# A change to a kernel

A Trainium2 kernel in raw Bass. Each change is traced through the code before it is run; then its result is given, and at the end why.

## The inputs

From the reference program:

~~~python
kernel_name = 'mk_lm_tower_d1_tok_ids1024_r4_288a64'
~~~

The reference program's inputs, by name, type and shape:

~~~text
x: int32 [4, 1024]
L0_tok_w1: float32 [64, 16]
L0_tok_b1: float32 [64]
L0_tok_w2: float32 [64, 64]
L0_tok_b2: float32 [64]
L0_tok_w3: float32 [64, 64]
L0_tok_b3: float32 [64]
L0_tok_wo: float32 [256, 64]
L0_tok_bo: float32 [256]
L0_tok_impulse_scale: float32 []
L0_attn_rms_mix_w: float32 [256]
L0_attn_rms_ffn_w: float32 [256]
L0_attn_Wg: float32 [256, 256]
L0_attn_bg: float32 [256]
L0_attn_Wv: float32 [256, 256]
L0_attn_bv: float32 [256]
L0_attn_Wd: float32 [256, 256]
L0_attn_bd: float32 [256]
L0_attn_W_gate: float32 [768, 256]
L0_attn_W_up: float32 [768, 256]
L0_attn_W_out: float32 [256, 768]
L0_ffn_w1: float32 [256, 1024]
L0_ffn_b1: float32 [1024]
L0_ffn_w2: float32 [1024, 256]
L0_ffn_b2: float32 [256]
~~~

## The kernel

This version passes the check below. Parts that the changes do not touch are left out, as marked.

~~~python
from contextlib import ExitStack
import concourse.bass as bass
from concourse import mybir
F32 = mybir.dt.float32
F32R = mybir.dt.float32r
I32 = mybir.dt.int32
I16 = mybir.dt.int16
ALU = mybir.AluOpType
ACT = mybir.ActivationFunctionType
P = 128
CH = 512
NT = CH // P
BITS = 16
HID = 64
D = 256
KD = D // P
TWO_PI = 6.283185
TURNS = 30.0 / 6.283185307179586
ROUND = 12582912.0
QUANT = 256.0
SEG = 64
LN_EPS, RMS_EPS = 1e-5, 1e-6
RA = 3
RG = 3
RM = 2
EARLY = 3
LATE = ((), (3,), (), (4,), (5,), ())
ACT_GRID = ((), (3,), (4,), (5,), (6,), (7,), ())
ACT_OPERAND = ((), (0,), (1, 2), (3,), (4,), (5,), ())
def tower(nc, ids, ids_rows, w1, w2, w3, wo, bo, impulse, vectors, w_gvd, w_gu, w_out, f_w1, f_w2, f_b2,
          out):
    NTOK = ids.shape[0]
    NCH = NTOK // CH
    NPAIR = NCH // 2
    FS = w_out.shape[0] // P
    FF = f_w2.shape[0] // P
    NG = 3 * KD
    assert NCH % 2 == 0 and NCH >= 6
    REST = EARLY + sum(len(v) for v in LATE)
    with ExitStack() as ctx:
        def sb(name, shape, dt=F32):
            return ctx.enter_context(nc.sbuf_tensor(name, shape, dt))
        def sem(name):
            return ctx.enter_context(nc.semaphore(name))
        arena = sb("arena", [P, 18432])
        place = {}
# ... lines 47 to 59 left out
        gvd = place["gvd"].rearrange("p (g k n) -> p g k n", g=3, k=KD)
# ... lines 61 to 66 left out
        st_gvd = place["gvd"][:, 0:1536]
        st_gu = place["grid"]
        st_out = arena[:, 9728:9728 + 1536]
        st_w1 = place["mag"]
        st_w2 = place["pos"]
        assert used == 18432 and 512 + 4096 + 2048 + 3072 == 9728
        bits_i = arena[0:2 * BITS, 0:2048].bitcast(I32)
        bits_f = arena[0:2 * BITS, 0:2048].rearrange("p (j n) -> p j n", n=CH)
        sines = arena[:, 2048:4096].rearrange("p (j n) -> p j n", n=CH)
        turns = place["h3"].rearrange("p (j n) -> p j n", n=CH)
        whole = place["gvd"][:, 1536:2560].rearrange("p (b n) -> p b n", n=CH)
        wt1, wt2, wt3 = (place["gvd"][:, 2560 + n * P:2560 + (n + 1) * P] for n in range(3))
        wt1 = wt1[0:2 * BITS]
        sines3 = sb("sines3", [P, NPAIR, CH])
        xt = [sb(f"xt_{s}", [P, KD, CH], F32R) for s in ("a_hi", "a_lo", "b_hi", "b_lo")]
# ... lines 82 to 86 left out
            return [sb(f"{name}_{s}", [P, blocks, width], F32R) for s in ("hi", "lo")]
        wgvd, wgu, wout = pair("wgvd", KD, 3 * D), pair("wgu", KD, 2 * FS * P), pair("wout", FS, D)
        wf1, wf2 = pair("wf1", KD, FF * P), pair("wf2", FF, D)
        wemb = sb("wemb", [P, D])
        b2t = sb("b2t", [P, D])
        ident = sb("ident", [P, P])
        vecs = sb("vecs", [P, 3 + 5 * KD + FF])
        bias_t = vecs[:, 0:3]
        norm_w = vecs[:, 3:3 + 2 * KD].rearrange("p (n k) -> p n k", n=2)
        gvd_b = vecs[:, 3 + 2 * KD:3 + 5 * KD].rearrange("p (g k) -> p g k", g=3)
        f1_b = vecs[:, 3 + 5 * KD:]
        ids_r = place["gvd"][:, 2944:2944 + NCH * NT].bitcast(I32)
        imp = sb("imp", [P, 1])
        act_s = sb("act_s", [P, NCH * NT])
        shift = sb("shift", [2 * BITS, 1], I32)
        ones_i = sb("ones_i", [2 * BITS, 1], I32)
        bitmask = sb("bitmask", [2 * BITS, 1], I32)
# ... lines 104 to 118 left out
        bank = [ctx.enter_context(nc.psum_tensor(f"bank{n}", [P, CH], F32)) for n in range(8)]
        mmb = bank[0:4]
        trb = bank[4:6]
        rowb = bank[6:8]
        loads = {n: sem(f"load_{n}") for n in ("tok", "small", "gvd", "gu", "out", "w1", "w2")}
        s_const = sem("const_ready")
        s_mask = sem("mask_ready")
        s_bits = sem("bits_ready")
        s_tok_mm = sem("tok_mm")
        s_tok_t = sem("tok_turns")
        s_tok_k = sem("tok_whole")
        s_tok_r = sem("tok_reduced")
        s_tok_y = sem("tok_sine")
        s_whi = sem("weights_hi")
        s_wsc = sem("weights_scaled")
        s_wlo_v = sem("weights_lo_vector")
        s_wlo_p = sem("weights_lo_pool")
        K = {}
# ... lines 137 to 167 left out
        stored = stage("stored", 16)
        def wait(eng, what, c, n, behind=0):
            s, per = what
            value = (c - behind) * per + n
            if isinstance(c, int):
                if value > 0:
                    eng.wait_ge(s, value)
            else:
                eng.wait_ge(s, value)
# ... lines 177 to 179 left out
        USES = FF10 + FF
        assert USES % len(mmb) == 0
        def bank_free(eng, i, first, use):
# ... lines 183 to 209 left out
            else:
                wait(eng, pos_rdy, c, use - FF10 + 1)
        def iterations(eng, body):
            body(0, 0, 0)
            between_first(eng)
            body(1, 1, 0)
            with eng.Fori(0, NPAIR - 1) as r:
                body(2 * r + 2, 2, r + 1)
                body(2 * r + 3, 3, r + 1)
            body(NCH, NCH, NPAIR)
            body(NCH + 1, NCH + 1, NPAIR)
        def between_first(eng):
            late[eng]()
        late = {}
        def active(first, looped_offset):
            return 0 <= first - looped_offset < NCH
        block = ctx.enter_context(nc.Block())
        @block.sync
        def _(sp):
            tok, small = loads["tok"], loads["small"]
            by_pair = ids.rearrange("(j g n) -> g j n", g=2, n=CH)
            for g in range(2):
                dst = bits_i[g * BITS:(g + 1) * BITS, :].rearrange("p (j n) -> p j n", n=CH)
                sp.dma_start(dst, by_pair[g].partition_broadcast(BITS)).then_inc(tok, 16)
            sp.wait_ge(s_const, 3)
            for g in range(2):
                c0, c1 = g * HID, (g + 1) * HID
                sp.dma_start(wt1[g * BITS:(g + 1) * BITS, c0:c1], w1).then_inc(tok, 16)
                sp.dma_start(wt2[c0:c1, c0:c1], w2).then_inc(tok, 16)
                sp.dma_start(wt3[c0:c1, c0:c1], w3).then_inc(tok, 16)
            sp.dma_start(vecs[:], vectors).then_inc(tok, 16)
            sp.dma_start(ids_r, ids_rows).then_inc(small, 16)
            sp.dma_start(imp[:], impulse.partition_broadcast(P)).then_inc(small, 16)
            sp.dma_start(b2t[:], f_b2.partition_broadcast(P)).then_inc(stored[0], 16)
            sp.dma_start(wemb[0:HID, :], wo).then_inc(small, 16)
            sp.dma_start(wemb[HID:HID + 1, :], bo.rearrange("(o d) -> o d", o=1)).then_inc(small, 16)
            for name, dst, src in (("gvd", st_gvd, w_gvd), ("gu", st_gu, w_gu), ("out", st_out, w_out),
                                   ("w1", st_w1, f_w1), ("w2", st_w2, f_w2)):
                src = src.rearrange("(k p) n -> p k n", p=P)
                sp.dma_start(dst.rearrange("p (k n) -> p k n", k=src.shape[1]), src).then_inc(loads[name], 16)
            o = out.rearrange("(c t p) d -> c p t d", t=NT, p=P)
            def body(i, first, pair_):
                if active(first, 2):
                    wait(sp, y_rdy, i - 2, 2)
                    sp.dma_start(o[i - 2], h3[:, first % 2]).then_inc(stored[0], 16)
            late[sp] = lambda: None
            iterations(sp, body)
            sp.wait_ge(stored[0], 16 * (NCH + 1))
        NTOKLOAD, NSMALL = 16 * (2 + 2 * 3 + 1), 16 * 4
        @block.gpsimd
        def _(pool):
            nc.gpsimd.memset(wt1[:], 0.0).then_inc(s_const, 1)
            nc.gpsimd.memset(wt2[:], 0.0).then_inc(s_const, 1)
            nc.gpsimd.memset(wt3[:], 0.0).then_inc(s_const, 1)
            nc.gpsimd.iota(shift[:], pattern=[[0, 1]], base=0, channel_multiplier=1).then_inc(s_const, 1)
            nc.gpsimd.memset(ones_i[:], 1).then_inc(s_const, 1)
            nc.gpsimd.memset(ident[:], 0.0).then_inc(s_const, 1)
            pool.wait_ge(s_const, 6)
            nc.gpsimd.affine_select(out=ident[:], in_=ident[:], compare_op=ALU.not_equal, fill=1.0, base=0,
                                    pattern=[[-1, P]], channel_multiplier=1).then_inc(s_const, 1)
            nc.gpsimd.memset(expo[:], -0.5).then_inc(s_const, 1)
            nc.gpsimd.memset(quarter[:], -0.25).then_inc(s_const, 1)
            pool.wait_ge(s_const, 9)
            nc.gpsimd.memset(x3[HID:HID + 1, :], 1.0).then_inc(s_const, 1)
            def setup_late():
                n = 0
                for name, stg, (hi, lo), scale, order in (("out", st_out, wout, 0.5, 0), ("w1", st_w1, wf1, QUANT, 1),
                                                          ("w2", st_w2, wf2, None, 2)):
                    flat = lambda v: v[:].rearrange("p k n -> p (k n)")
                    pool.wait_ge(s_whi, 3 + order)
                    if scale is not None:
                        nc.gpsimd.tensor_scalar(stg, stg, scale, 0.0, ALU.mult, ALU.add).then_inc(s_wsc, 1)
                        n += 1
                        pool.wait_ge(s_wsc, n)
                    nc.gpsimd.tensor_tensor(flat(lo), stg, flat(hi).bitcast(F32), ALU.subtract).then_inc(s_wlo_p, 1)
            late[pool] = setup_late
            def decay(c, k):
                wait(pool, gvd_th, c, 3 * k + 3)
                apart(pool)
                nc.gpsimd.tensor_scalar(dec_t[:, k], dec_t[:, k], 0.499, 0.5, ALU.mult,
# ... lines 290 to 298 left out
            def body(i, first, pair_):
                if active(first, 1):
                    swiglu_lo(i - 1, 0)
                if active(first, 2):
                    difference(i - 2, EARLY)
                if active(first, 0):
                    wait(pool, mv_rdy, i, 1)
                    apart(pool)
                    nc.gpsimd.tensor_scalar(nmean[:], mv[:, :, 0], -1.0, 0.0, ALU.mult, ALU.add)
                    nc.gpsimd.tensor_scalar(pin[:, 0:NT], mv[:, :, 1], 1.0, LN_EPS, ALU.mult, ALU.add)
                    nc.gpsimd.tensor_scalar(pin[:, NT:], mv[:, :, 1], 1.0 + RMS_EPS, RMS_EPS * LN_EPS, ALU.mult,
                                            ALU.add).then_inc(ln1_step[0], 1)
                    wait(pool, ln1_step, i, 1)
                    nc.gpsimd.tensor_tensor(scales[:], pin[:], expo[:, 0:2 * NT], ALU.pow).then_inc(ln1_rdy[0], 1)
                for f in range(1, FS):
                    if active(first, 1):
                        swiglu_lo(i - 1, f)
                    if active(first, 2) and EARLY + f < FF:
                        difference(i - 2, EARLY + f)
                    if f == FS - 1 and active(first, 0):
                        wait(pool, ln1_rdy, i, 1)
                        wait(pool, h_rdy, i, 1)
                        wait(pool, x2_rdy, i, 2, behind=1)
                        apart(pool)
                        for t in range(NT):
                            ins = nc.gpsimd.tensor_scalar(x[:, t], h[:, t], nmean[:, t:t + 1], scales[:, t:t + 1],
                                                          ALU.add, ALU.mult)
                        ins.then_inc(x_rdy[0], 1)
                if active(first, 0):
                    decay(i, 0)
                if active(first, 1):
                    wait(pool, mv3_rdy, i - 1, 1)
                    apart(pool)
                    nc.gpsimd.tensor_scalar(pin3[:], mv3[:, :, 1], 1.0, LN_EPS, ALU.mult, ALU.add).then_inc(ln3_step[0], 1)
                    wait(pool, ln3_step, i - 1, 1)
                    nc.gpsimd.tensor_tensor(rstd3[:], pin3[:], expo[:, 0:NT], ALU.pow).then_inc(ln3_rdy[0], 1)
                if active(first, 0):
                    decay(i, 1)
                if active(first, 1):
                    difference(i - 1, 0)
                if active(first, 0):
                    wait(pool, sq_rdy, i, 1)
                    apart(pool)
                    nc.gpsimd.tensor_scalar(pin2[:], ss[:], 1.0 / D, RMS_EPS, ALU.mult, ALU.add).then_inc(r2_step[0], 1)
                    wait(pool, r2_step, i, 1)
                    nc.gpsimd.tensor_tensor(r2[:], pin2[:], expo[:, 0:NT], ALU.pow).then_inc(r2_rdy[0], 1)
                if active(first, 1):
                    difference(i - 1, 1)
                if active(first, 0):
                    wait(pool, xn2_rdy, i, 1)
                    nc.gpsimd.tensor_tensor(place["x2"], place["x2"], place["h"], ALU.add).then_inc(hx_rdy[0], 1)
                if active(first, 1):
                    for b in range(2, EARLY):
                        difference(i - 1, b)
            iterations(pool, body)
        @block.tensor
        def _(pe):
            pe.wait_ge(loads["tok"], NTOKLOAD)
            for layer, w in enumerate((wt1, wt2, wt3)):
                for j in range(NPAIR):
                    if layer == 0:
                        pe.wait_ge(s_bits, 1)
                        src = bits_f[:, j]
                    else:
                        pe.wait_ge(s_tok_y, (layer - 1) * NPAIR + j + 1)
                        pe.wait_ge(s_tok_t, (layer - 1) * NPAIR + j + 1)
                        src = sines[:, j]
# ... lines 366 to 410 left out
            def body(i, first, pair_):
                if active(first, 0):
                    if first == 0:
                        pe.wait_ge(loads["small"], NSMALL)
                        pe.wait_ge(s_const, 10)
                    wait(pe, h3_rdy, i - 1, 2, behind=1)
                    embed(i)
                if active(first, 1):
# ... lines 419 to 424 left out
                    for f in range(FS):
                        gate_up(i, first, f)
                        if f == 2:
                            if first == 1:
                                pe.wait_ge(s_wlo_p, 1)
                            if active(first, 0):
                                wait(pe, h_rdy, i, 1)
                            else:
# ... lines 433 to 441 left out
                if active(first, 0):
# ... lines 443 to 447 left out
                    for n in range(NG):
                        use = GVD0 + n
                        bank_free(pe, i, first, use)
                        col = (n % 3 * KD + n // 3) * P
                        product(mmb[use % 4][:], wgvd, slice(col, col + P), xta).then_inc(gvd_mm[0], 1)
                if active(first, 2):
                    wait(pe, ffn_rdy, i - 2, FF)
                    down(i, first, 0)
                    down(i, first, 1)
                if active(first, 1):
# ... lines 458 to 461 left out
                if active(first, 1):
                    wait(pe, t4_hi, i - 1, KD)
                    wait(pe, t4_lo, i - 1, KD)
                    if first == 1:
                        pe.wait_ge(s_wlo_p, 3)
                if active(first, 0):
                    wait(pe, scan_rdy, i, KD)
                    for half in range(2):
# ... lines 470 to 481 left out
                    if b == FF - 2 and active(first, 0):
                        wait(pe, xn2_rdy, i, 1)
                        to_columns(xn, t3_mm)
            late[pe] = lambda: None
            iterations(pe, body)
        @block.scalar
        def _(act):
            for layer in range(3):
                for j in range(NPAIR):
                    act.wait_ge(s_tok_r, layer * NPAIR + j + 1)
                    dst = sines3[:, j] if layer == 2 else sines[:, j]
                    if layer == 1:
                        act.wait_ge(s_tok_mm, NPAIR + j + 1)
                    nc.scalar.activation(dst, turns[:, j], ACT.Sin, scale=TWO_PI).then_inc(s_tok_y, 1)
                if layer == 0:
                    act.wait_ge(loads["small"], NSMALL)
                    act.wait_ge(loads["gvd"], 16)
                    for k in range(KD):
                        ins = nc.scalar.activation(wgvd[0][:, k], st_gvd.rearrange("p (k n) -> p k n", k=KD)[:, k], ACT.Copy,
                                                   scale=norm_w[:, 0, k:k + 1])
                    ins.then_inc(s_whi, 1)
            act.wait_ge(loads["gu"], 16)
            for k in range(KD):
                ins = nc.scalar.activation(wgu[0][:, k], st_gu.rearrange("p (k n) -> p k n", k=KD)[:, k], ACT.Copy,
                                           scale=norm_w[:, 1, k:k + 1])
            ins.then_inc(s_whi, 1)
            def setup_late():
                for name, stg, w, scale in (("out", st_out, wout, 0.5), ("w1", st_w1, wf1, QUANT), ("w2", st_w2, wf2, 1.0)):
                    act.wait_ge(loads[name], 16)
                    nc.scalar.activation(w[0][:].rearrange("p k n -> p (k n)"), stg, ACT.Copy, scale=scale).then_inc(s_whi, 1)
            late[act] = setup_late
            def take_sines(c, parity, pair_):
                wait(act, emb_mm, c, 2, behind=1)
                half = slice(parity * HID, (parity + 1) * HID)
                src = sines3[half, pair_] if isinstance(pair_, int) else sines3[half, bass.ds(pair_, 1), :].rearrange("p o n -> p (o n)")
                nc.scalar.activation(x3[0:HID, :], src, ACT.Copy).then_inc(x3_rdy[0], 1)
            def hi_parts(c, mm, dst, done):
                for k in range(KD):
                    wait(act, mm, c, k + 1)
                    nc.scalar.activation(dst[0][:, k], trb[k][:], ACT.Copy).then_inc(done[0], 1)
# ... lines 522 to 528 left out
            def to_operand(c, b):
                wait(act, gelu_rdy, c, b + 1)
                nc.scalar.activation(ffn[:, b], pos[:, b], ACT.Copy).then_inc(ffn_rdy[0], 1)
            act.wait_ge(s_tok_y, 3 * NPAIR)
            take_sines(0, 0, 0)
            act.wait_ge(s_mask, 6)
            def body(i, first, pair_):
                parity = first % 2
                def take_embedding():
                    wait(act, hx_rdy, i, 1, behind=1)
                    for t in range(NT):
                        if t % 2 == 0:
                            wait(act, emb_mm, i, t // 2 + 1)
                        if isinstance(i, int):
                            s = act_s[:, NT * i + t:NT * i + t + 1]
                        else:
                            s = act_s[:, bass.ds(NT * i + t, 1)]
                        ins = nc.scalar.activation(h[:, t], rowb[t // 2][:, t % 2 * D:(t % 2 + 1) * D], ACT.Copy, scale=s)
                    ins.then_inc(h_rdy[0], 1)
                if active(first, 1):
                    c = i - 1
                    if first == 1:
                        act.wait_ge(s_wlo_p, 3)
                        act.wait_ge(s_wlo_v, 2 * KD)
                    for f in range(FS + 1):
                        if f < FS:
                            wait(act, gu_mm, c, 2 * f + 1)
                            wait(act, sw_lo_rdy, c, f - 1)
                            nc.scalar.activation(th[:, f % 2], mmb[(GU0 + 2 * f) % 4][:], ACT.Tanh,
# ... lines 558 to 576 left out
                        to_operand(i - 2, b)
                elif active(first, 0):
                    take_embedding()
                    take_sines(i + 1, 1 - parity, pair_)
                if active(first, 0):
                    hi_parts(i, t1_mm, xta, t1_hi)
                if active(first, 1) and active(first, 2):
                    for b in range(REST, FF):
                        to_operand(i - 2, b)
                if active(first, 0):
                    wait(act, t2_mm, i, 2, behind=1)
                    for n in range(NG):
                        g, k = n % 3, n // 3
                        wait(act, gvd_mm, i, n + 1)
                        nc.scalar.activation(gvd[:, g, k], mmb[(GVD0 + n) % 4][:], ACT.Tanh, bias=gvd_b[:, g, k:k + 1],
                                             scale=1.0 if g == 1 else 0.5).then_inc(gvd_th[0], 1)
                if active(first, 1):
                    hi_parts(i - 1, t4_mm, xtb, t4_hi)
                for b in range(FF):
                    if active(first, 1):
# ... lines 597 to 612 left out
        @block.vector
        def _(dve):
            V = nc.vector
            dve.wait_ge(s_const, 5)
            V.tensor_scalar(shift[:], shift[:], BITS - 1, None, ALU.bitwise_and).then_inc(s_mask, 1)
            dve.wait_ge(s_mask, 1)
            V.tensor_tensor(bitmask[:], ones_i[:], shift[:], ALU.logical_shift_left).then_inc(s_mask, 1)
            dve.wait_ge(loads["tok"], NTOKLOAD)
            dve.wait_ge(s_mask, 2)
            V.tensor_tensor(bits_i, bits_i, bitmask[:].broadcast_to([2 * BITS, NPAIR * CH]), ALU.bitwise_and).then_inc(s_mask, 1)
            dve.wait_ge(s_mask, 3)
            V.tensor_scalar(arena[0:2 * BITS, 0:2048], bits_i, 0.0, 0.5, ALU.is_gt, ALU.subtract).then_inc(s_bits, 1)
            V.tensor_scalar(bias_t, bias_t, TURNS, None, ALU.mult).then_inc(s_bits, 1)
            dve.wait_ge(s_bits, 2)
            def split_lo(stg, w, n):
                v = stg.rearrange("p (k n) -> p k n", k=KD)
                for k in range(KD):
                    V.scalar_tensor_tensor(out=w[1][:, k], in0=v[:, k], scalar=norm_w[:, n, k:k + 1],
                                           in1=w[0][:, k].bitcast(F32), op0=ALU.mult, op1=ALU.subtract).then_inc(s_wlo_v, 1)
            for layer in range(3):
                for j in range(NPAIR):
                    n = layer * NPAIR + j
                    scale = 2 * TURNS if layer == 0 else TURNS
                    dve.wait_ge(s_tok_mm, n + 1)
                    if layer:
                        dve.wait_ge(s_tok_y, n - NPAIR + 1)
                    V.tensor_scalar(turns[:, j], mmb[j][:], scale, bias_t[:, layer:layer + 1], ALU.mult,
                                    ALU.add).then_inc(s_tok_t, 1)
                    dve.wait_ge(s_tok_t, n + 1)
                    V.tensor_scalar(whole[:, j % 2], turns[:, j], ROUND, ROUND, ALU.add, ALU.subtract).then_inc(s_tok_k, 1)
                    dve.wait_ge(s_tok_k, n + 1)
                    V.tensor_tensor(turns[:, j], turns[:, j], whole[:, j % 2], ALU.subtract).then_inc(s_tok_r, 1)
            dve.wait_ge(loads["small"], NSMALL)
            V.tensor_scalar(ids_r[:], ids_r[:], (1 << BITS) - 1, None, ALU.bitwise_and).then_inc(s_mask, 1)
            dve.wait_ge(s_mask, 4)
            V.tensor_scalar(act_s[:], ids_r[:], 1.0, imp[:, 0:1], ALU.min, ALU.mult).then_inc(s_mask, 1)
            V.tensor_scalar(gvd_b[:, 0], gvd_b[:, 0], 0.5, None, ALU.mult)
            V.tensor_scalar(gvd_b[:, 2], gvd_b[:, 2], 0.5, None, ALU.mult)
            V.tensor_scalar(f1_b[:], f1_b[:], QUANT, None, ALU.mult)
            dve.wait_ge(stored[0], 16)
            V.tensor_scalar(b2t[:], b2t[:], QUANT, None, ALU.mult).then_inc(s_mask, 1)
            dve.wait_ge(s_whi, 1)
            split_lo(st_gvd, wgvd, 0)
            dve.wait_ge(s_whi, 2)
            split_lo(st_gu, wgu, 1)
            late[dve] = lambda: None
            def lo_parts(c, hi_done, dst, done):
                for k in range(KD):
                    wait(dve, hi_done, c, k + 1)
                    V.tensor_tensor(dst[1][:, k], trb[k][:], dst[0][:, k].bitcast(F32), ALU.subtract).then_inc(done[0], 1)
# ... lines 663 to 667 left out
            def interpolate(c, b):
                g = grid[:, b % RG]
                wait(dve, diff_rdy, c, b + 1)
                wait(dve, seg_rdy, c, b + 1)
                V.tensor_tensor(g[:, 1], g[:, 1], mag[:, b], ALU.mult).then_inc(prod_rdy[0], 1)
                wait(dve, prod_rdy, c, b + 1)
                V.scalar_tensor_tensor(out=g[:, 0], in0=g[:, 1], scalar=1.0 / SEG, in1=g[:, 0], op0=ALU.mult,
                                       op1=ALU.add).then_inc(interp_rdy[0], 1)
                if b + 2 < FF:
                    segments(c, b + 2)
                wait(dve, interp_rdy, c, b + 1)
                wait(dve, pos_rdy, c, b + 1)
                V.scalar_tensor_tensor(out=pos[:, b], in0=g[:, 0], scalar=QUANT, in1=pos[:, b], op0=ALU.mult,
                                       op1=ALU.add).then_inc(gelu_rdy[0], 1)
# ... lines 682 to 699 left out
            def body(i, first, pair_):
# ... lines 701 to 752 left out
                else:
                    if active(first, 0):
                        first_stats()
                        first_norm()
                        lo_parts(i, t1_hi, xta, t1_lo)
                    if active(first, 2):
                        for b in range(EARLY, FF):
                            interpolate(i - 2, b)
                if active(first, 0):
                    for k in range(KD):
                        wait(dve, gvd_th, i, 3 * k + 2)
                        V.scalar_tensor_tensor(out=val_t[:, k], in0=gate_t[:, k], scalar=1.0, in1=val_t[:, k], op0=ALU.add,
                                               op1=ALU.mult).then_inc(xs_rdy[0], 1)
                for k in range(KD):
                    if active(first, 0):
                        wait(dve, dec_rdy, i, k + 1)
                        wait(dve, xs_rdy, i, k + 1)
                        start = carry[:, k:k + 1] if parity else 0.0
                        V.tensor_tensor_scan(gate_t[:, k], dec_t[:, k], val_t[:, k], start, ALU.mult, ALU.add).then_inc(scan_rdy[0], 1)
                    if k == 0 and active(first, 1):
                        third_norm(i - 1)
                if active(first, 2):
                    final(i - 2, parity, 0)
                if active(first, 0) and parity == 0:
                    wait(dve, scan_rdy, i, KD)
# ... lines 778 to 780 left out
                if active(first, 0):
                    for half in range(2):
# ... lines 783 to 785 left out
                        wait(dve, x_rdy, i, 1)
                        V.scalar_tensor_tensor(out=flat(x2), in0=trb[half][:], scalar=0.5, in1=flat(x), op0=ALU.mult,
                                               op1=ALU.add).then_inc(x2_rdy[0], 1)
                if active(first, 1):
                    segments(i - 1, 0)
                if active(first, 2):
                    final(i - 2, parity, 1)
# ... lines 793 to 804 left out
                        interpolate(i - 1, b)
                    if b == 1 and active(first, 0):
                        lo_parts(i, t3_hi, xta, t3_lo)
            iterations(dve, body)
def kernel(**inputs):
    import numpy as _np
    import concourse.bacc as _bacc
# ... lines 812 to 818 left out
    vectors = [_np.concatenate([a[t + n], a[t + n]]) for n in ("b1", "b2", "b3")]
    for name in (g + "rms_mix_w", g + "rms_ffn_w", g + "bg", g + "bv", g + "bd", f + "b1"):
        vectors += list(a[name].reshape(-1, P))
    laid = [
        ("ids", a["x"].reshape(-1)), ("ids_rows", a["x"].reshape(-1, P).T),
        ("t_w1", a[t + "w1"].T), ("t_w2", a[t + "w2"].T), ("t_w3", a[t + "w3"].T),
        ("t_wo", a[t + "wo"].T), ("t_bo", a[t + "bo"]),
        ("impulse", a[t + "impulse_scale"].reshape(1)),
        ("vectors", _np.stack(vectors, axis=1)),
        ("w_gvd", _np.concatenate([a[g + "Wg"].T, a[g + "Wv"].T, a[g + "Wd"].T], axis=1)),
# ... lines 829 to 834 left out
    for name, v in laid:
        v = _np.ascontiguousarray(v)
        arrays[name] = v
        args.append(nc.dram_tensor(name, v.shape, _mybir.dt.from_np(v.dtype), kind="ExternalInput").ap())
    width = a[t + "wo"].shape[0]
    o = nc.dram_tensor("out", (batch * length, width), _mybir.dt.float32, kind="ExternalOutput").ap()
# ... lines 841 to 844 left out
~~~

## The check

Each version is built for the chip and then run in the instruction-level simulator with its race detector on. The run must end, and the outputs must be finite and agree with the reference within bounds. A version can fail by a data race, a semaphore race, a deadlock, NaN or inf, wrong values, a read of memory that it has not written, or a refusal by the build. The simulator fills memory that was never written with NaN and refuses most reads of bytes that still belong to an earlier tile.

## Change 1, to the kernel above

~~~diff
--- before.py
+++ after.py
@@ -27,7 +27,7 @@
 LATE = ((), (3,), (), (4,), (5,), ())
 ACT_GRID = ((), (3,), (4,), (5,), (6,), (7,), ())
 ACT_OPERAND = ((), (0,), (1, 2), (3,), (4,), (5,), ())
-def tower(nc, ids, ids_rows, w1, w2, w3, wo, bo, impulse, vectors, w_gvd, w_gu, w_out, f_w1, f_w2, f_b2,
+def tower(nc, ids, ids_rows, w_sine, w_emb, impulse, vectors, w_gvd, w_gu, w_out, f_w1, f_w2, f_b2,
           out):
     NTOK = ids.shape[0]
     NCH = NTOK // CH
@@ -75,7 +75,8 @@
         sines = arena[:, 2048:4096].rearrange("p (j n) -> p j n", n=CH)
         turns = place["h3"].rearrange("p (j n) -> p j n", n=CH)
         whole = place["gvd"][:, 1536:2560].rearrange("p (b n) -> p b n", n=CH)
-        wt1, wt2, wt3 = (place["gvd"][:, 2560 + n * P:2560 + (n + 1) * P] for n in range(3))
+        wt = place["gvd"][:, 2560:2560 + 3 * P]
+        wt1, wt2, wt3 = (wt[:, n * P:(n + 1) * P] for n in range(3))
         wt1 = wt1[0:2 * BITS]
         sines3 = sb("sines3", [P, NPAIR, CH])
         xt = [sb(f"xt_{s}", [P, KD, CH], F32R) for s in ("a_hi", "a_lo", "b_hi", "b_lo")]
@@ -120,17 +121,19 @@
         mmb = bank[0:4]
         trb = bank[4:6]
         rowb = bank[6:8]
-        loads = {n: sem(f"load_{n}") for n in ("tok", "small", "gvd", "gu", "out", "w1", "w2")}
+        loads = {n: sem(f"load_{n}") for n in ("ids", "tok", "small", "gvd", "gu", "out", "w1", "w2")}
         s_const = sem("const_ready")
         s_mask = sem("mask_ready")
         s_bits = sem("bits_ready")
+        s_bias = sem("sine_bias_ready")
+        s_act = sem("act_scale_ready")
+        s_vecs = sem("biases_scaled")
         s_tok_mm = sem("tok_mm")
         s_tok_t = sem("tok_turns")
         s_tok_k = sem("tok_whole")
         s_tok_r = sem("tok_reduced")
         s_tok_y = sem("tok_sine")
         s_whi = sem("weights_hi")
-        s_wsc = sem("weights_scaled")
         s_wlo_v = sem("weights_lo_vector")
         s_wlo_p = sem("weights_lo_pool")
         K = {}
@@ -211,78 +214,51 @@
                 wait(eng, pos_rdy, c, use - FF10 + 1)
         def iterations(eng, body):
             body(0, 0, 0)
-            between_first(eng)
             body(1, 1, 0)
             with eng.Fori(0, NPAIR - 1) as r:
                 body(2 * r + 2, 2, r + 1)
                 body(2 * r + 3, 3, r + 1)
             body(NCH, NCH, NPAIR)
             body(NCH + 1, NCH + 1, NPAIR)
-        def between_first(eng):
-            late[eng]()
-        late = {}
         def active(first, looped_offset):
             return 0 <= first - looped_offset < NCH
         block = ctx.enter_context(nc.Block())
         @block.sync
         def _(sp):
-            tok, small = loads["tok"], loads["small"]
             by_pair = ids.rearrange("(j g n) -> g j n", g=2, n=CH)
             for g in range(2):
                 dst = bits_i[g * BITS:(g + 1) * BITS, :].rearrange("p (j n) -> p j n", n=CH)
-                sp.dma_start(dst, by_pair[g].partition_broadcast(BITS)).then_inc(tok, 16)
-            sp.wait_ge(s_const, 3)
-            for g in range(2):
-                c0, c1 = g * HID, (g + 1) * HID
-                sp.dma_start(wt1[g * BITS:(g + 1) * BITS, c0:c1], w1).then_inc(tok, 16)
-                sp.dma_start(wt2[c0:c1, c0:c1], w2).then_inc(tok, 16)
-                sp.dma_start(wt3[c0:c1, c0:c1], w3).then_inc(tok, 16)
-            sp.dma_start(vecs[:], vectors).then_inc(tok, 16)
-            sp.dma_start(ids_r, ids_rows).then_inc(small, 16)
-            sp.dma_start(imp[:], impulse.partition_broadcast(P)).then_inc(small, 16)
-            sp.dma_start(b2t[:], f_b2.partition_broadcast(P)).then_inc(stored[0], 16)
-            sp.dma_start(wemb[0:HID, :], wo).then_inc(small, 16)
-            sp.dma_start(wemb[HID:HID + 1, :], bo.rearrange("(o d) -> o d", o=1)).then_inc(small, 16)
+                sp.dma_start(dst, by_pair[g].partition_broadcast(BITS)).then_inc(loads["ids"], 16)
+            sp.dma_start(wt, w_sine).then_inc(loads["tok"], 16)
+            sp.dma_start(vecs[:], vectors).then_inc(loads["tok"], 16)
+            sp.dma_start(wemb[0:HID + 1, :], w_emb).then_inc(loads["small"], 16)
+            sp.dma_start(ids_r, ids_rows).then_inc(loads["small"], 16)
+            sp.dma_start(imp[:], impulse.partition_broadcast(P)).then_inc(loads["small"], 16)
             for name, dst, src in (("gvd", st_gvd, w_gvd), ("gu", st_gu, w_gu), ("out", st_out, w_out),
                                    ("w1", st_w1, f_w1), ("w2", st_w2, f_w2)):
                 src = src.rearrange("(k p) n -> p k n", p=P)
                 sp.dma_start(dst.rearrange("p (k n) -> p k n", k=src.shape[1]), src).then_inc(loads[name], 16)
+            sp.dma_start(b2t[:], f_b2.partition_broadcast(P)).then_inc(stored[0], 16)
             o = out.rearrange("(c t p) d -> c p t d", t=NT, p=P)
             def body(i, first, pair_):
                 if active(first, 2):
                     wait(sp, y_rdy, i - 2, 2)
                     sp.dma_start(o[i - 2], h3[:, first % 2]).then_inc(stored[0], 16)
-            late[sp] = lambda: None
             iterations(sp, body)
             sp.wait_ge(stored[0], 16 * (NCH + 1))
-        NTOKLOAD, NSMALL = 16 * (2 + 2 * 3 + 1), 16 * 4
+        NIDS, NTOKLOAD, NSMALL = 16 * 2, 16 * 2, 16 * 3
         @block.gpsimd
         def _(pool):
-            nc.gpsimd.memset(wt1[:], 0.0).then_inc(s_const, 1)
-            nc.gpsimd.memset(wt2[:], 0.0).then_inc(s_const, 1)
-            nc.gpsimd.memset(wt3[:], 0.0).then_inc(s_const, 1)
             nc.gpsimd.iota(shift[:], pattern=[[0, 1]], base=0, channel_multiplier=1).then_inc(s_const, 1)
             nc.gpsimd.memset(ones_i[:], 1).then_inc(s_const, 1)
             nc.gpsimd.memset(ident[:], 0.0).then_inc(s_const, 1)
-            pool.wait_ge(s_const, 6)
+            pool.wait_ge(s_const, 3)
             nc.gpsimd.affine_select(out=ident[:], in_=ident[:], compare_op=ALU.not_equal, fill=1.0, base=0,
                                     pattern=[[-1, P]], channel_multiplier=1).then_inc(s_const, 1)
             nc.gpsimd.memset(expo[:], -0.5).then_inc(s_const, 1)
             nc.gpsimd.memset(quarter[:], -0.25).then_inc(s_const, 1)
-            pool.wait_ge(s_const, 9)
+            pool.wait_ge(s_const, 6)
             nc.gpsimd.memset(x3[HID:HID + 1, :], 1.0).then_inc(s_const, 1)
-            def setup_late():
-                n = 0
-                for name, stg, (hi, lo), scale, order in (("out", st_out, wout, 0.5, 0), ("w1", st_w1, wf1, QUANT, 1),
-                                                          ("w2", st_w2, wf2, None, 2)):
-                    flat = lambda v: v[:].rearrange("p k n -> p (k n)")
-                    pool.wait_ge(s_whi, 3 + order)
-                    if scale is not None:
-                        nc.gpsimd.tensor_scalar(stg, stg, scale, 0.0, ALU.mult, ALU.add).then_inc(s_wsc, 1)
-                        n += 1
-                        pool.wait_ge(s_wsc, n)
-                    nc.gpsimd.tensor_tensor(flat(lo), stg, flat(hi).bitcast(F32), ALU.subtract).then_inc(s_wlo_p, 1)
-            late[pool] = setup_late
             def decay(c, k):
                 wait(pool, gvd_th, c, 3 * k + 3)
                 apart(pool)
@@ -350,6 +326,11 @@
                 if active(first, 1):
                     for b in range(2, EARLY):
                         difference(i - 1, b)
+                if first == 0:
+                    pool.wait_ge(s_whi, 5)
+                    flat = lambda v: v[:].rearrange("p k n -> p (k n)")
+                    nc.gpsimd.tensor_tensor(flat(wf2[1]), st_w2, flat(wf2[0]).bitcast(F32),
+                                            ALU.subtract).then_inc(s_wlo_p, 1)
             iterations(pool, body)
         @block.tensor
         def _(pe):
@@ -357,7 +338,7 @@
             for layer, w in enumerate((wt1, wt2, wt3)):
                 for j in range(NPAIR):
                     if layer == 0:
-                        pe.wait_ge(s_bits, 1)
+                        pe.wait_ge(s_bits, j + 1)
                         src = bits_f[:, j]
                     else:
                         pe.wait_ge(s_tok_y, (layer - 1) * NPAIR + j + 1)
@@ -412,7 +393,7 @@
                 if active(first, 0):
                     if first == 0:
                         pe.wait_ge(loads["small"], NSMALL)
-                        pe.wait_ge(s_const, 10)
+                        pe.wait_ge(s_const, 7)
                     wait(pe, h3_rdy, i - 1, 2, behind=1)
                     embed(i)
                 if active(first, 1):
@@ -426,7 +407,7 @@
                         gate_up(i, first, f)
                         if f == 2:
                             if first == 1:
-                                pe.wait_ge(s_wlo_p, 1)
+                                pe.wait_ge(s_wlo_v, 2 * KD + 1)
                             if active(first, 0):
                                 wait(pe, h_rdy, i, 1)
                             else:
@@ -463,7 +444,8 @@
                     wait(pe, t4_hi, i - 1, KD)
                     wait(pe, t4_lo, i - 1, KD)
                     if first == 1:
-                        pe.wait_ge(s_wlo_p, 3)
+                        pe.wait_ge(s_wlo_v, 2 * KD + 2)
+                        pe.wait_ge(s_wlo_p, 1)
                 if active(first, 0):
                     wait(pe, scan_rdy, i, KD)
                     for half in range(2):
@@ -482,34 +464,18 @@
                     if b == FF - 2 and active(first, 0):
                         wait(pe, xn2_rdy, i, 1)
                         to_columns(xn, t3_mm)
-            late[pe] = lambda: None
             iterations(pe, body)
         @block.scalar
         def _(act):
-            for layer in range(3):
-                for j in range(NPAIR):
-                    act.wait_ge(s_tok_r, layer * NPAIR + j + 1)
-                    dst = sines3[:, j] if layer == 2 else sines[:, j]
-                    if layer == 1:
-                        act.wait_ge(s_tok_mm, NPAIR + j + 1)
-                    nc.scalar.activation(dst, turns[:, j], ACT.Sin, scale=TWO_PI).then_inc(s_tok_y, 1)
-                if layer == 0:
-                    act.wait_ge(loads["small"], NSMALL)
-                    act.wait_ge(loads["gvd"], 16)
-                    for k in range(KD):
-                        ins = nc.scalar.activation(wgvd[0][:, k], st_gvd.rearrange("p (k n) -> p k n", k=KD)[:, k], ACT.Copy,
-                                                   scale=norm_w[:, 0, k:k + 1])
+            def scaled_hi(n, name, stg, w, k, scale):
+                if k in (0, None):
+                    act.wait_ge(loads[name], 16)
+                if k is None:
+                    ins = nc.scalar.activation(w[0][:].rearrange("p k n -> p (k n)"), stg, ACT.Copy, scale=scale)
+                else:
+                    ins = nc.scalar.activation(w[0][:, k], stg.rearrange("p (k n) -> p k n", k=KD)[:, k], ACT.Copy, scale=scale)
+                if k in (KD - 1, None):
                     ins.then_inc(s_whi, 1)
-            act.wait_ge(loads["gu"], 16)
-            for k in range(KD):
-                ins = nc.scalar.activation(wgu[0][:, k], st_gu.rearrange("p (k n) -> p k n", k=KD)[:, k], ACT.Copy,
-                                           scale=norm_w[:, 1, k:k + 1])
-            ins.then_inc(s_whi, 1)
-            def setup_late():
-                for name, stg, w, scale in (("out", st_out, wout, 0.5), ("w1", st_w1, wf1, QUANT), ("w2", st_w2, wf2, 1.0)):
-                    act.wait_ge(loads[name], 16)
-                    nc.scalar.activation(w[0][:].rearrange("p k n -> p (k n)"), stg, ACT.Copy, scale=scale).then_inc(s_whi, 1)
-            late[act] = setup_late
             def take_sines(c, parity, pair_):
                 wait(act, emb_mm, c, 2, behind=1)
                 half = slice(parity * HID, (parity + 1) * HID)
@@ -529,12 +495,33 @@
             def to_operand(c, b):
                 wait(act, gelu_rdy, c, b + 1)
                 nc.scalar.activation(ffn[:, b], pos[:, b], ACT.Copy).then_inc(ffn_rdy[0], 1)
-            act.wait_ge(s_tok_y, 3 * NPAIR)
-            take_sines(0, 0, 0)
-            act.wait_ge(s_mask, 6)
+            def turns_of(n):
+                layer, j = divmod(n, NPAIR)
+                act.wait_ge(s_tok_mm, n + 1)
+                nc.scalar.activation(turns[:, j], mmb[j][:], ACT.Identity, bias=bias_t[:, layer:layer + 1],
+                                     scale=2 * TURNS if layer == 0 else TURNS).then_inc(s_tok_t, 1)
+            def sine(n):
+                layer, j = divmod(n, NPAIR)
+                act.wait_ge(s_tok_r, n + 1)
+                if layer == 1:
+                    act.wait_ge(s_tok_mm, n + 1)
+                dst = sines3[:, j] if layer == 2 else sines[:, j]
+                nc.scalar.activation(dst, turns[:, j], ACT.Sin, scale=-TWO_PI).then_inc(s_tok_y, 1)
+            act.wait_ge(s_bias, 1)
+            for n in range(3 * NPAIR):
+                turns_of(n)
+                if n:
+                    sine(n - 1)
+                if n == 2 * NPAIR + 1:
+                    act.wait_ge(s_tok_y, n)
+                    take_sines(0, 0, 0)
+            sine(3 * NPAIR - 1)
+            act.wait_ge(s_vecs, 1)
             def body(i, first, pair_):
                 parity = first % 2
                 def take_embedding():
+                    if first == 0:
+                        act.wait_ge(s_act, 2)
                     wait(act, hx_rdy, i, 1, behind=1)
                     for t in range(NT):
                         if t % 2 == 0:
@@ -548,8 +535,7 @@
                 if active(first, 1):
                     c = i - 1
                     if first == 1:
-                        act.wait_ge(s_wlo_p, 3)
-                        act.wait_ge(s_wlo_v, 2 * KD)
+                        act.wait_ge(s_wlo_v, 2 * KD + 1)
                     for f in range(FS + 1):
                         if f < FS:
                             wait(act, gu_mm, c, 2 * f + 1)
@@ -577,6 +563,10 @@
                         to_operand(i - 2, b)
                 elif active(first, 0):
                     take_embedding()
+                    for n, (name, stg, w) in enumerate((("gvd", st_gvd, wgvd), ("gu", st_gu, wgu))):
+                        for k in range(KD):
+                            scaled_hi(n, name, stg, w, k, norm_w[:, n, k:k + 1])
+                    act.wait_ge(s_tok_y, 3 * NPAIR)
                     take_sines(i + 1, 1 - parity, pair_)
                 if active(first, 0):
                     hi_parts(i, t1_mm, xta, t1_hi)
@@ -590,6 +580,13 @@
                         wait(act, gvd_mm, i, n + 1)
                         nc.scalar.activation(gvd[:, g, k], mmb[(GVD0 + n) % 4][:], ACT.Tanh, bias=gvd_b[:, g, k:k + 1],
                                              scale=1.0 if g == 1 else 0.5).then_inc(gvd_th[0], 1)
+                if first == 0:
+                    for n, (name, stg, w, scale) in enumerate((("out", st_out, wout, 0.5), ("w1", st_w1, wf1, QUANT),
+                                                               ("w2", st_w2, wf2, 1.0))):
+                        scaled_hi(KD + n, name, stg, w, None, scale)
+                if first == 1:
+                    act.wait_ge(s_wlo_v, 2 * KD + 2)
+                    act.wait_ge(s_wlo_p, 1)
                 if active(first, 1):
                     hi_parts(i - 1, t4_mm, xtb, t4_hi)
                 for b in range(FF):
@@ -613,49 +610,47 @@
         @block.vector
         def _(dve):
             V = nc.vector
-            dve.wait_ge(s_const, 5)
+            dve.wait_ge(s_const, 2)
             V.tensor_scalar(shift[:], shift[:], BITS - 1, None, ALU.bitwise_and).then_inc(s_mask, 1)
             dve.wait_ge(s_mask, 1)
             V.tensor_tensor(bitmask[:], ones_i[:], shift[:], ALU.logical_shift_left).then_inc(s_mask, 1)
-            dve.wait_ge(loads["tok"], NTOKLOAD)
+            dve.wait_ge(loads["ids"], NIDS)
             dve.wait_ge(s_mask, 2)
-            V.tensor_tensor(bits_i, bits_i, bitmask[:].broadcast_to([2 * BITS, NPAIR * CH]), ALU.bitwise_and).then_inc(s_mask, 1)
-            dve.wait_ge(s_mask, 3)
-            V.tensor_scalar(arena[0:2 * BITS, 0:2048], bits_i, 0.0, 0.5, ALU.is_gt, ALU.subtract).then_inc(s_bits, 1)
-            V.tensor_scalar(bias_t, bias_t, TURNS, None, ALU.mult).then_inc(s_bits, 1)
-            dve.wait_ge(s_bits, 2)
-            def split_lo(stg, w, n):
+            for j in range(NPAIR):
+                cols = slice(j * CH, (j + 1) * CH)
+                V.tensor_tensor(bits_i[:, cols], bits_i[:, cols], bitmask[:].broadcast_to([2 * BITS, CH]),
+                                ALU.bitwise_and).then_inc(s_mask, 1)
+                dve.wait_ge(s_mask, 3 + j)
+                V.tensor_scalar(bits_f[:, j], bits_i[:, cols], 0.0, 0.5, ALU.is_gt, ALU.subtract).then_inc(s_bits, 1)
+                if j == 0:
+                    dve.wait_ge(loads["tok"], NTOKLOAD)
+                    V.tensor_scalar(bias_t, bias_t, TURNS, None, ALU.mult).then_inc(s_bias, 1)
+            for n in range(3 * NPAIR):
+                j = n % NPAIR
+                dve.wait_ge(s_tok_t, n + 1)
+                V.tensor_scalar(whole[:, j % 2], turns[:, j], ROUND, None, ALU.add).then_inc(s_tok_k, 1)
+                dve.wait_ge(s_tok_k, n + 1)
+                V.scalar_tensor_tensor(out=turns[:, j], in0=whole[:, j % 2], scalar=ROUND, in1=turns[:, j],
+                                       op0=ALU.subtract, op1=ALU.subtract).then_inc(s_tok_r, 1)
+                if n == NPAIR:
+                    dve.wait_ge(loads["small"], NSMALL)
+                    V.tensor_scalar(ids_r[:], ids_r[:], (1 << BITS) - 1, None, ALU.bitwise_and).then_inc(s_act, 1)
+                    dve.wait_ge(s_act, 1)
+                    V.tensor_scalar(act_s[:], ids_r[:], 1.0, imp[:, 0:1], ALU.min, ALU.mult).then_inc(s_act, 1)
+                    V.tensor_scalar(gvd_b[:, 0], gvd_b[:, 0], 0.5, None, ALU.mult)
+                    V.tensor_scalar(gvd_b[:, 2], gvd_b[:, 2], 0.5, None, ALU.mult)
+                    V.tensor_scalar(f1_b[:], f1_b[:], QUANT, None, ALU.mult).then_inc(s_vecs, 1)
+            def split_lo(n, stg, w, k):
+                if k == 0:
+                    dve.wait_ge(s_whi, n + 1)
                 v = stg.rearrange("p (k n) -> p k n", k=KD)
-                for k in range(KD):
-                    V.scalar_tensor_tensor(out=w[1][:, k], in0=v[:, k], scalar=norm_w[:, n, k:k + 1],
-                                           in1=w[0][:, k].bitcast(F32), op0=ALU.mult, op1=ALU.subtract).then_inc(s_wlo_v, 1)
-            for layer in range(3):
-                for j in range(NPAIR):
-                    n = layer * NPAIR + j
-                    scale = 2 * TURNS if layer == 0 else TURNS
-                    dve.wait_ge(s_tok_mm, n + 1)
-                    if layer:
-                        dve.wait_ge(s_tok_y, n - NPAIR + 1)
-                    V.tensor_scalar(turns[:, j], mmb[j][:], scale, bias_t[:, layer:layer + 1], ALU.mult,
-                                    ALU.add).then_inc(s_tok_t, 1)
-                    dve.wait_ge(s_tok_t, n + 1)
-                    V.tensor_scalar(whole[:, j % 2], turns[:, j], ROUND, ROUND, ALU.add, ALU.subtract).then_inc(s_tok_k, 1)
-                    dve.wait_ge(s_tok_k, n + 1)
-                    V.tensor_tensor(turns[:, j], turns[:, j], whole[:, j % 2], ALU.subtract).then_inc(s_tok_r, 1)
-            dve.wait_ge(loads["small"], NSMALL)
-            V.tensor_scalar(ids_r[:], ids_r[:], (1 << BITS) - 1, None, ALU.bitwise_and).then_inc(s_mask, 1)
-            dve.wait_ge(s_mask, 4)
-            V.tensor_scalar(act_s[:], ids_r[:], 1.0, imp[:, 0:1], ALU.min, ALU.mult).then_inc(s_mask, 1)
-            V.tensor_scalar(gvd_b[:, 0], gvd_b[:, 0], 0.5, None, ALU.mult)
-            V.tensor_scalar(gvd_b[:, 2], gvd_b[:, 2], 0.5, None, ALU.mult)
-            V.tensor_scalar(f1_b[:], f1_b[:], QUANT, None, ALU.mult)
-            dve.wait_ge(stored[0], 16)
-            V.tensor_scalar(b2t[:], b2t[:], QUANT, None, ALU.mult).then_inc(s_mask, 1)
-            dve.wait_ge(s_whi, 1)
-            split_lo(st_gvd, wgvd, 0)
-            dve.wait_ge(s_whi, 2)
-            split_lo(st_gu, wgu, 1)
-            late[dve] = lambda: None
+                V.scalar_tensor_tensor(out=w[1][:, k], in0=v[:, k], scalar=norm_w[:, n, k:k + 1],
+                                       in1=w[0][:, k].bitcast(F32), op0=ALU.mult, op1=ALU.subtract).then_inc(s_wlo_v, 1)
+            def whole_lo(n, stg, w, scale):
+                dve.wait_ge(s_whi, n + 1)
+                flat = lambda v: v[:].rearrange("p k n -> p (k n)")
+                V.scalar_tensor_tensor(out=flat(w[1]), in0=stg, scalar=scale, in1=flat(w[0]).bitcast(F32),
+                                       op0=ALU.mult, op1=ALU.subtract).then_inc(s_wlo_v, 1)
             def lo_parts(c, hi_done, dst, done):
                 for k in range(KD):
                     wait(dve, hi_done, c, k + 1)
@@ -753,8 +748,11 @@
                 else:
                     if active(first, 0):
                         first_stats()
+                        for k in range(KD):
+                            split_lo(0, st_gvd, wgvd, k)
                         first_norm()
                         lo_parts(i, t1_hi, xta, t1_lo)
+                        split_lo(1, st_gu, wgu, 0)
                     if active(first, 2):
                         for b in range(EARLY, FF):
                             interpolate(i - 2, b)
@@ -763,6 +761,8 @@
                         wait(dve, gvd_th, i, 3 * k + 2)
                         V.scalar_tensor_tensor(out=val_t[:, k], in0=gate_t[:, k], scalar=1.0, in1=val_t[:, k], op0=ALU.add,
                                                op1=ALU.mult).then_inc(xs_rdy[0], 1)
+                        if first == 0 and k == 0:
+                            split_lo(1, st_gu, wgu, 1)
                 for k in range(KD):
                     if active(first, 0):
                         wait(dve, dec_rdy, i, k + 1)
@@ -771,6 +771,10 @@
                         V.tensor_tensor_scan(gate_t[:, k], dec_t[:, k], val_t[:, k], start, ALU.mult, ALU.add).then_inc(scan_rdy[0], 1)
                     if k == 0 and active(first, 1):
                         third_norm(i - 1)
+                if first == 1:
+                    dve.wait_ge(stored[0], 16)
+                    V.tensor_scalar(b2t[:], b2t[:], QUANT, None, ALU.mult).then_inc(s_mask, 1)
+                    dve.wait_ge(s_mask, NPAIR + 3)
                 if active(first, 2):
                     final(i - 2, parity, 0)
                 if active(first, 0) and parity == 0:
@@ -786,6 +790,8 @@
                         wait(dve, x_rdy, i, 1)
                         V.scalar_tensor_tensor(out=flat(x2), in0=trb[half][:], scalar=0.5, in1=flat(x), op0=ALU.mult,
                                                op1=ALU.add).then_inc(x2_rdy[0], 1)
+                if first == 0:
+                    whole_lo(2, st_out, wout, 0.5)
                 if active(first, 1):
                     segments(i - 1, 0)
                 if active(first, 2):
@@ -805,6 +811,8 @@
                         interpolate(i - 1, b)
                     if b == 1 and active(first, 0):
                         lo_parts(i, t3_hi, xta, t3_lo)
+                if first == 0:
+                    whole_lo(3, st_w1, wf1, QUANT)
             iterations(dve, body)
 def kernel(**inputs):
     import numpy as _np
@@ -819,10 +827,14 @@
     vectors = [_np.concatenate([a[t + n], a[t + n]]) for n in ("b1", "b2", "b3")]
     for name in (g + "rms_mix_w", g + "rms_ffn_w", g + "bg", g + "bv", g + "bd", f + "b1"):
         vectors += list(a[name].reshape(-1, P))
+    sine = _np.zeros((P, 3 * P), a[t + "w1"].dtype)
+    for n, name in enumerate(("w1", "w2", "w3")):
+        m = a[t + name].T
+        for c in range(2):
+            sine[c * m.shape[0]:(c + 1) * m.shape[0], n * P + c * HID:n * P + (c + 1) * HID] = m
     laid = [
         ("ids", a["x"].reshape(-1)), ("ids_rows", a["x"].reshape(-1, P).T),
-        ("t_w1", a[t + "w1"].T), ("t_w2", a[t + "w2"].T), ("t_w3", a[t + "w3"].T),
-        ("t_wo", a[t + "wo"].T), ("t_bo", a[t + "bo"]),
+        ("w_sine", sine), ("w_emb", _np.concatenate([a[t + "wo"].T, a[t + "bo"][None]])),
         ("impulse", a[t + "impulse_scale"].reshape(1)),
         ("vectors", _np.stack(vectors, axis=1)),
         ("w_gvd", _np.concatenate([a[g + "Wg"].T, a[g + "Wv"].T, a[g + "Wd"].T], axis=1)),
~~~

### Trace

1. Hunks in diff order.
- Signature: `w_sine, w_emb` replace `w1, w2, w3, wo, bo`.
- `wt` is columns 2560:2944 of `place["gvd"]`, with three 128-wide views.
- Semaphores: new `loads["ids"]`, `s_bias`, `s_act`, `s_vecs`; `s_wsc` gone.
- `late` hooks between body 0 and body 1 are removed.
- Sync: fewer loads, `b2t` last, new totals `NIDS, NTOKLOAD, NSMALL`.
- Pool: three memsets and `setup_late` go; one subtract for `wf2` closes body 0.
- PE: waits on `s_bits`, `s_const`, `s_wlo_v`, `s_wlo_p` are renumbered.
- ACT: `turns_of` reads `mmb` into `turns`; weight high parts move into body 0.
- DVE: bits per column block, sign-flipped reduction, low parts and the `b2t` scaling inside bodies.
- Host: packed `sine` and `w_emb`.

2. Load counts. `ids` takes two DMAs, 32 = `NIDS`. `tok` takes `wt` and `vecs`, 32. `small` takes `wemb`, `ids_r`, `imp`, 48. Every wait on these three asks for the full total; the Trainium skill's DMA page warns that, where two DMAs in flight share a semaphore, one's early completions can fill the other's count.

3. Are the zeros of the block-diagonal weights still present without the memsets and `sp.wait_ge(s_const, 3)`? Host `sine` starts from zeros; for w1, rows 0:16 and 16:32 go to column halves 0:64 and 64:128; w2 and w3 use rows 0:64 and 64:128. The DMA fills all 128 by 384 of `wt`, so no unwritten byte is read. `w_emb` has HID+1 rows, matching `wemb[0:HID + 1, :]`. The `laid` order matches the new signature as far as printed.

4. `s_const`: iota 1, ones 2, ident 3, affine 4, expo 5, quarter 6, `x3` row 7. DVE needs iota and ones, waits 2. Pool waits 3 before the affine, 6 before `x3`; PE waits 7. All agree.

5. Bit blocks. The sine phase uses `mmb[j]` for j below `NPAIR`, and 2048/512 gives four blocks, so take NPAIR = 4. `s_mask` reaches 2, then j=0 makes 3 and DVE waits `3 + j` = 3; j=3 makes 6 and waits 6. `s_bits` becomes j+1, which PE awaits for `bits_f[:, j]`. The conversion is in place, element over element, and touches only block j. At j=0 DVE waits for `tok` and scales `bias_t`; ACT waits `s_bias` 1. No compute instruction is needed to release that load.

6. Sine pipeline, n = 0..11. ACT issues turns(0), turns(1), sine(0), turns(2), sine(1) and so on. Could turns(4) wait for a matmul that waits for a later sine? It needs `s_tok_mm` 5, PE layer 1 j=0, which needs `s_tok_y` 1 and `s_tok_t` 1; sine(0) was issued at n=1. Middle trip: turns(8) needs PE layer 2 j=0, which needs `s_tok_y` 5, and sine(4) was issued at n=5. Last: turns(11) needs `s_tok_y` 8, and sine(7) was issued at n=8. No cycle.

7. Reuse of buffers there. turns(4) overwrites `turns[:, 0]`: DVE finished with it because sine(0) waited `s_tok_r` 1, and PE's layer-1 start waited for sine(0). Bank j is rewritten only after `s_tok_t`, now raised by ACT's reader. Layer-1 sine waits `s_tok_mm` n+1 before overwriting `sines[:, j]`. The semaphores cover each crossing.

8. Arithmetic. `whole` = turns + ROUND, rounded when stored in fp32; then (whole − ROUND) − turns is the negated fraction. `scale=-TWO_PI` restores the sign. DVE waits `s_tok_k` between the two. `ACT.Identity` with a [P, 1] SBUF bias and an immediate scale reading PSUM is a form the skill's ScalarE page describes: func(scale*in + bias). Values hold.

9. Early `take_sines(0, 0, 0)` at n = 9. sine(8) is layer 2, j=0, so `sines3[:, 0]`; it is the ninth increment and `act.wait_ge(s_tok_y, n)` asks for 9. Chunk 0 uses pair 0, parity 0. Chunk 1 is taken in body 0 after the wait for 12. Good.

10. Bias and scale readiness. DVE at n=4 raises `s_act` to 1, waits it, raises 2; ACT waits 2 in the first `take_embedding`. `s_vecs` sits on the third of three in-order DVE writes; the skill calls the VectorE queue strict FIFO. `ids_r` lies at 2944 and above, past `wt`; the tanh writes to `gvd` that cover it come after `s_act` 2.

11. High parts: `scaled_hi` increments once per weight: gvd 1, gu 2, out 3, w1 4, w2 5. Consumers wait 1, 2, 3, 4 on DVE and 5 on Pool. Low counts: gvd 2, gu 4, out 5, w1 6; PE and ACT ask for 5 and 6, Pool's single increment is asked as 1. In-place scaling is gone, and staging times 0.5 or QUANT minus high gives the same low part.

12. Does `gvd` tanh overwrite `st_gvd` or `wt` while still read? DVE runs both `split_lo(0, ...)` before `lo_parts(i, t1_hi, xta, t1_lo)`, and `gvd_mm` products need those low parts; PE's own wait is in left-out lines. PE finished `wt` before turns(11) could run. That closes apart from the unseen wait.

13. Could body 0 deadlock? DVE needs `s_whi` 1 and 2 after `first_stats`; ACT issues both right after `take_embedding`, before anything needing DVE's `t1_lo`. `split_lo(1, st_gu, wgu, 1)` follows `gvd_th` 2, needing PE's products. A hidden PE wait for `s_wlo_v` 4 before these would cycle; gvd itself needs only 2 of those counts, and the lines are left out. `whole_lo(2)` needs `s_whi` 3, issued by ACT after its six tanh. `whole_lo(3)` and Pool's subtract end body 0 behind ACT work with no dependence on them. No printed cycle.

14. Staging lifetime. `st_gu` is `grid`, now read into body 0; whether body 0 writes `grid` is not printed, though its users by name are FFN steps starting in body 1. `st_w1` and `st_w2` are `mag` and `pos`. The old ACT wait for `s_wlo_p` 3 before the first `th` write is weakened to `s_wlo_v` 5, which covers gvd, gu and out only; `s_wlo_v` 6 and `s_wlo_p` 1 come before `hi_parts(i - 1, t4_mm, ...)` and the FF loop. If `th` lay over `mag` or `pos` this would race; the placement is left out, and the wait matches `st_out`.

15. `b2t`. DVE at body 1 waits `stored[0]` 16. Could an output store supply it? The first store awaits `y_rdy` of chunk 0, finished by `final` in body 2, after this wait. Then `s_mask` goes from 6 to 7 = `NPAIR + 3`. The scaling precedes the first `final`; the end total `16 * (NCH + 1)` is unchanged.

16. Weighing. No printed line yields a failure. The riskiest new access is the later read of `st_w1` and `st_w2` beside ACT's earlier `th` writes; the line that protects `mag` and `pos` is `act.wait_ge(s_wlo_p, 1)` with `act.wait_ge(s_wlo_v, 2 * KD + 2)` at `first == 1`. The residual risk is an overlap in unseen placement, which would be a data race. The forecast is a pass.

Verdict before the run: it passes the check (chance of passing: 76 in 100).

### Result

The version passed the check.

## Why change 1 passed

A near version failed with a data race:

~~~text
RaceCondition: Serialization hazard (Pool instruction with Q7 core 4 writing SBUF partitions 64-79 then Pool instruction with Q7 core 0 writing SBUF partitions 64-79): the earlier instruction is Pool instruction #11 and engine Pool is only synchronized with Pool instructions through #8 when the current instruction issues; two Q7 cores both reading, or both writing, the same 16 SBUF partitions at the same time can corrupt data and hang the Pool engine (seen on trn2 hardware). Make the Pool engine wait for the earlier instruction's completion before it issues the current one.
Earlier instruction:
[cut]
~~~

From that version to this one:

~~~diff
--- before.py
+++ after.py
@@ -258,4 +258,5 @@
             nc.gpsimd.memset(expo[:], -0.5).then_inc(s_const, 1)
             nc.gpsimd.memset(quarter[:], -0.25).then_inc(s_const, 1)
+            pool.wait_ge(s_const, 6)
             nc.gpsimd.memset(x3[HID:HID + 1, :], 1.0).then_inc(s_const, 1)
             def decay(c, k):
@@ -432,6 +433,4 @@
                         product(mmb[use % 4][:], wgvd, slice(col, col + P), xta).then_inc(gvd_mm[0], 1)
                 if active(first, 2):
-                    if first == 2:
-                        pe.wait_ge(s_wlo_p, 1)
                     wait(pe, ffn_rdy, i - 2, FF)
                     down(i, first, 0)
@@ -447,4 +446,5 @@
                     if first == 1:
                         pe.wait_ge(s_wlo_v, 2 * KD + 2)
+                        pe.wait_ge(s_wlo_p, 1)
                 if active(first, 0):
                     wait(pe, scan_rdy, i, KD)
@@ -772,5 +772,5 @@
                     if k == 0 and active(first, 1):
                         third_norm(i - 1)
-                if first == 2:
+                if first == 1:
                     dve.wait_ge(stored[0], 16)
                     V.tensor_scalar(b2t[:], b2t[:], QUANT, None, ALU.mult).then_inc(s_mask, 1)
~~~

The easiest place to break is Pool's start-up, where the change renumbers `s_const`. `memset(expo[:], -0.5)` and `memset(quarter[:], -0.25)` are followed by `memset(x3[HID:HID + 1, :], 1.0)`, whose operand starts at partition 64. Its core 0 therefore serves partitions 64-79, while an operand that starts at 0 and reaches those partitions uses core 4 there.

The rule comes from the message: two Q7 cores both writing the same 16 partitions need a wait between them. The Trainium skill's GPSIMD page supports the premise that Pool program order does not hold cores back.

`pool.wait_ge(s_const, 6)` satisfies it. Iota, ones, ident, affine, expo and quarter give exactly 6, so every earlier increment has arrived before the `x3` write. Before the change, `pool.wait_ge(s_const, 9)` did this, with three more memsets counted.

The near version lacked only that line in this block. Its message has core 4, then core 0, writing 64-79, with Pool synchronized only through #8. Likely #8 is the ident memset covered by `wait_ge(s_const, 3)`, #11 is quarter, and the later instruction is the `x3` memset; the message does not name the pair. The simulator pass itself settles nothing about a chip; the hazard is one seen on trn2.

The trace in hindsight. The forecast was right. Step 4 decided it in part: it counted "6 before `x3`" correctly against six increments, but gave no reason for that wait and never mapped Q7 cores to partition 64. Step 16 ranked a different access as riskiest.

Steps 12, 13 and 14 rested on left-out lines: PE's own wait for low parts, a possible hidden PE wait, and the placement of `th`, `mag` and `pos`. The pass settles, in the simulator, that none of these raced or deadlocked on the run schedule. Step 10 leaned on a strict FIFO queue for three DVE writes behind one increment; the check accepted it.

To carry over. When Pool set-up instructions are removed and a semaphore renumbered, recount the wait before any Pool write that starts at another partition, because its Q7 cores map differently from those of the preceding full-height writes.
